# A change to a kernel

A Trainium2 kernel in Tile. Each change is traced through the code before it is run; then its result is given, and at the end why.

## The inputs

The reference program's inputs, by name, type and shape:

~~~text
x: float32 [16, 1024, 256]
adj: int32 [1024, 1024]
L0_gnn_W: float32 [256, 256]
L0_gnn_a: float32 [128]
L1_gnn_W: float32 [256, 256]
L1_gnn_a: float32 [512, 1]
L2_gnn_W: float32 [256, 256]
L2_gnn_a: float32 [4, 128]
L3_gnn_W: float32 [256, 256]
L3_gnn_a: float32 [512, 1]
~~~

## The kernel

This version passes the check below.

~~~python
import math
from contextlib import ExitStack
import concourse.bass as bass
import concourse.tile as tile
from concourse import mybir
from concourse._compat import with_exitstack
from concourse.masks import make_identity
F32 = mybir.dt.float32
BF16 = mybir.dt.bfloat16
I32 = mybir.dt.int32
U8 = mybir.dt.uint8
AF = mybir.ActivationFunctionType
ALU = mybir.AluOpType
AX = mybir.AxisListType
PSUM = bass.MemoryType.PSUM
P = 128
EPS = 1e-5
SHIFT = 60.0
EXP_SHIFT = math.exp(SHIFT)
STREAMS = 4
WBUFS = 19
PREPARATION = (0, 0, 1, 2, 3, 3, 4, 4, 5, 5, 5, 5, 6, 6, 7, 7, 8, 9)
LAYERS = [
    (4, 0.2, 0, 0),
    (1, 0.2, 0, 0),
    (4, 0.2, 128, 1),
    (1, 0.01, 0, 1),
]
@with_exitstack
def kernel_body(ctx: ExitStack, tc: tile.TileContext, x, adj, ws, avs, out):
    nc = tc.nc
    B, N, F = x.shape
    C = N // P
    K = F // P
    HALF = C // 2
    const = ctx.enter_context(tc.tile_pool(name="const", bufs=1))
    ident = const.tile([P, P], F32, name="ident")
    make_identity(nc, ident)
    neghalf = const.tile([P, C], F32, name="neghalf")
    nc.gpsimd.memset(neghalf, -0.5)
    half1 = const.tile([P, 1], F32, name="half1")
    nc.gpsimd.memset(half1, 0.5)
    ones = const.tile([P, P], F32, name="ones")
    nc.gpsimd.memset(ones, 1.0)
    masks = [const.tile([P, C, N], U8, name=f"mask{i}") for i in range(2)]
    wx = []
    for l, (H, _, _, _) in enumerate(LAYERS):
        wx.append(const.tile([P, K, F + 2 * H], F32, name=f"wx{l}"))
    nbias = [const.tile([P, 1], F32, name=f"nbias{l}") for l in range(len(LAYERS))]
    rbias = [const.tile([P, 1], F32, name=f"rbias{l}") for l in range(len(LAYERS))]
    with tc.tile_pool(name="wprep", bufs=2) as wp, tc.tile_pool(
        name="wpsum", bufs=2, space=PSUM
    ) as wps:
        for l, (H, slope, hs, _) in enumerate(LAYERS):
            D = F // H
            nc.sync.dma_start(out=wx[l][:, :, 0:F], in_=ws[l].rearrange("(k p) f -> p k f", p=P))
            a_bc = wp.tile([P, 2, H, D], F32, name="a_bc")
            for part in range(2):
                nc.scalar.dma_start(
                    out=a_bc[:, part],
                    in_=bass.AP(tensor=avs[l].tensor, offset=avs[l].offset + part * D,
                                ap=[[0, P], [hs, H], [1, D]]),
                )
            for k in range(K):
                for part in range(2):
                    prod = wp.tile([P, H, D], F32, name="prod")
                    nc.vector.tensor_mul(
                        prod, wx[l][:, k, 0:F].rearrange("p (h d) -> p h d", h=H), a_bc[:, part])
                    nc.vector.tensor_reduce(
                        wx[l][:, k, F + part * H:F + (part + 1) * H], prod, AX.X, ALU.add)
            sq = wp.tile([P, K, H], F32, name="sq")
            wd = wx[l][:, :, F + H:F + 2 * H]
            nc.vector.tensor_tensor(sq, wd, wd, op=ALU.mult)
            pn = wps.tile([P, H], F32, name="pn")
            for k in range(K):
                nc.tensor.matmul(pn, lhsT=ones, rhs=sq[:, k, :], start=(k == 0),
                                 stop=(k == K - 1))
            bound = wp.tile([P, 1], F32, name="bound")
            nc.vector.tensor_reduce(bound, pn, AX.X, ALU.max)
            nc.gpsimd.tensor_tensor(bound, bound, half1, op=ALU.pow)
            nc.vector.tensor_scalar(nbias[l], bound, -16.01 * slope, None, op0=ALU.mult)
            nc.vector.tensor_scalar(rbias[l], bound, -16.01 * (1.0 - slope), SHIFT,
                                    op0=ALU.mult, op1=ALU.add)
    with tc.tile_pool(name="mprep", bufs=2) as mp, tc.tile_pool(
        name="mpsum", bufs=2, space=PSUM
    ) as mps:
        identb = mp.tile([P, P], BF16, name="identb", bufs=1)
        nc.vector.tensor_copy(identb, ident)
        for ic in range(C):
            a_raw = mp.tile([P, N], I32, name="a_raw")
            nc.sync.dma_start(out=a_raw, in_=adj[ic * P:(ic + 1) * P, :])
            sgn = mp.tile([P, N], BF16, name="sgn")
            nc.vector.tensor_scalar(sgn, a_raw, -1.0, 1.0, op0=ALU.max, op1=ALU.min)
            pm = mps.tile([P, C, P], BF16, name="pm")
            for jc in range(C):
                nc.tensor.transpose(pm[:, jc, :], sgn[:, jc * P:(jc + 1) * P], identb)
            for m, op in ((0, ALU.is_gt), (1, ALU.not_equal)):
                nc.vector.tensor_scalar(masks[m][:, :, ic * P:(ic + 1) * P], pm, 0.0, None, op0=op)
    xpool = ctx.enter_context(tc.tile_pool(name="xpool", bufs=STREAMS))
    prep = ctx.enter_context(tc.tile_pool(name="prep", bufs=2))
    small = ctx.enter_context(tc.tile_pool(name="small", bufs=4))
    work = ctx.enter_context(tc.tile_pool(name="work", bufs=2))
    ps_g = ctx.enter_context(tc.tile_pool(name="ps_g", bufs=2, space=PSUM))
    ps_acc = ctx.enter_context(tc.tile_pool(name="ps_acc", bufs=2, space=PSUM))
    dram = ctx.enter_context(tc.tile_pool(name="dram", bufs=4, space=bass.MemoryType.DRAM))
    ps_p = ctx.enter_context(tc.tile_pool(name="ps_p", bufs=2, space=PSUM))
    L = len(LAYERS)
    steps = order_of_steps(B, L)
    xs = {}
    state = [dict() for _ in steps]
    def load(b):
        xs[b] = xpool.tile([P, C, F], F32, name="x")
        nc.sync.dma_start(out=xs[b], in_=x[b].rearrange("(c p) f -> p c f", p=P))
    def preparation(n):
        b, l = steps[n]
        H, slope, _, _ = LAYERS[l]
        D = F // H
        st = state[n]
        def stats(half):
            if half == 0:
                st["mv"] = small.tile([P, C, 2], F32, name="mv")
                st["bn"] = small.tile([P, C, 6], F32, name="bn")
            for c in range(half * HALF, (half + 1) * HALF):
                nc.vector.bn_stats(st["bn"][:, c, :], xs[b][:, c, :])
                nc.vector.bn_aggr(st["mv"][:, c, :], st["bn"][:, c, :])
            if half == 1:
                rstd = st["rstd"] = small.tile([P, C], F32, name="rstd")
                nc.gpsimd.tensor_scalar(rstd, st["mv"][:, :, 1], EPS, None, op0=ALU.add)
                nc.gpsimd.tensor_tensor(rstd, rstd, neghalf, op=ALU.pow)
                shift = st["shift"] = small.tile([P, C], F32, name="shift")
                nc.gpsimd.tensor_tensor(shift, st["mv"][:, :, 0], rstd, op=ALU.mult)
                nc.gpsimd.tensor_scalar(shift, shift, -1.0, None, op0=ALU.mult)
        def normalise(half):
            xn = st["xn", half] = prep.tile([P, HALF, F], F32, name="t4", bufs=3)
            for q in range(HALF):
                c = half * HALF + q
                nc.scalar.activation(xn[:, q, :], xs[b][:, c, :], AF.Identity,
                                     bias=st["shift"][:, c:c + 1], scale=st["rstd"][:, c:c + 1])
        def transpose(half, k):
            if k == 0:
                st["hT", half] = prep.tile([P, K, HALF * P], F32, name="hT")
            pt = ps_p.tile([P, HALF, P], F32, name="pp")
            for q in range(HALF):
                nc.tensor.transpose(pt[:, q, :], st["xn", half][:, q, k * P:(k + 1) * P], ident)
            nc.scalar.activation(st["hT", half][:, k, :], pt.rearrange("p q i -> p (q i)"),
                                 AF.Relu)
        def project(c):
            if c == 0:
                st["whx"] = prep.tile([P, C, H, D + 1], F32, name="whx", bufs=3)
                st["sd"] = small.tile([P, C, 2 * H], F32, name="sd")
            whx = st["whx"]
            half, q = divmod(c, HALF)
            pw = ps_p.tile([P, F + 2 * H], F32, name="pp")
            for k in range(K):
                nc.tensor.matmul(pw, lhsT=st["hT", half][:, k, q * P:(q + 1) * P],
                                 rhs=wx[l][:, k, :], start=(k == 0), stop=(k == K - 1))
            nc.scalar.activation(whx[:, c, :, D], pw[:, F + H:F + 2 * H], AF.Exp, bias=nbias[l],
                                 scale=slope)
            nc.scalar.activation(st["sd"][:, c, :], pw[:, F:F + 2 * H], AF.Copy)
            if H == 1:
                nc.scalar.activation(whx[:, c, 0, 0:D], pw[:, 0:D], AF.Copy,
                                     scale=whx[:, c, 0, D:D + 1])
            else:
                nc.scalar.activation(whx[:, c, :, 0:D],
                                     pw[:, 0:F].rearrange("p (h d) -> p h d", h=H), AF.Copy)
                nc.gpsimd.tensor_tensor(whx[:, c, :, 0:D], whx[:, c, :, 0:D],
                                        whx[:, c, :, D:D + 1].to_broadcast([P, H, D]),
                                        op=ALU.mult)
        def factors():
            sd = st["sd"]
            rcol = st["rcol"] = small.tile([P, C, H], F32, name="rcol")
            nc.scalar.activation(rcol, sd[:, :, H:2 * H], AF.Exp, bias=rbias[l],
                                 scale=1.0 - slope)
            gcol = st["gcol"] = small.tile([P, C, H], F32, name="gcol")
            nc.scalar.activation(gcol, sd[:, :, 0:H], AF.Exp, bias=rbias[l],
                                 scale=-(1.0 - slope))
            nc.gpsimd.tensor_scalar(gcol, gcol, EXP_SHIFT, None, op0=ALU.min)
        def rows():
            pt = ps_p.tile([C * H, P], F32, name="pp")
            nc.tensor.transpose(pt, st["gcol"].rearrange("p c h -> p (c h)"), ident)
            gT = small.tile([C * H, P], F32, name="gT", bufs=2)
            nc.scalar.activation(gT, pt, AF.Copy)
            st["grow"] = dram.tile([H, C, P], F32, name="grow")
            nc.sync.dma_start(out=st["grow"].rearrange("h c i -> c h i"), in_=gT)
        out = [lambda: stats(0), lambda: stats(1), lambda: normalise(0), lambda: normalise(1)]
        for half in range(2):
            out += [lambda half=half, k=k: transpose(half, k) for k in range(K)]
            out += [lambda c=c: project(c) for c in range(half * HALF, (half + 1) * HALF)]
        return list(zip(PREPARATION, out + [factors, rows], strict=True))
    def fetch(n, h):
        gs = state[n]["gs", h] = work.tile([P, N], F32, name="gs", bufs=2)
        nc.sync.dma_start(out=gs, in_=state[n]["grow"][h].rearrange("c i -> (c i)")
                          .partition_broadcast(P))
    def broadcast(n, h):
        g = state[n]["g", h] = ps_g.tile([P, N], F32, name="g")
        nc.scalar.activation(g, state[n]["gs", h], AF.Copy)
    def weights(n, h, jc):
        w = state[n]["w", h, jc] = work.tile([P, N], F32, name="w", bufs=WBUFS)
        nc.vector.scalar_tensor_tensor(w, state[n]["g", h], state[n]["rcol"][:, jc, h:h + 1],
                                       masks[LAYERS[steps[n][1]][3]][:, jc, :],
                                       op0=ALU.max, op1=ALU.mult)
    def aggregate(n, h, i0, per):
        H = LAYERS[steps[n][1]][0]
        D = F // H
        st = state[n]
        if h == 0 and i0 == 0:
            st["y"] = work.tile([P, C, H, D + 1], F32, name="y")
        acc = ps_acc.tile([P, per, D + 1], F32, name="acc")
        cols = P // 2 if H > 1 else P
        for q in range(per):
            for jc in range(C):
                for o in range((i0 + q) * P, (i0 + q + 1) * P, cols):
                    nc.tensor.matmul(acc[o % P:o % P + cols, q, :],
                                     lhsT=st["w", h, jc][:, o:o + cols],
                                     rhs=st["whx"][:, jc, h, :], start=(jc == 0),
                                     stop=(jc == C - 1))
        nc.scalar.activation(st["y"][:, i0:i0 + per, h, :], acc, AF.Copy)
    def finish(n):
        b, l = steps[n]
        H = LAYERS[l][0]
        D = F // H
        st = state[n]
        def views(half):
            s = slice(half * HALF, (half + 1) * HALF)
            return (xs[b][:, s, :].rearrange("p c (h d) -> p (c h) d", h=H),
                    st["y"][:, s, :, 0:D].rearrange("p c h d -> p (c h) d"),
                    st["r"][:, s, :].rearrange("p c h -> p (c h)"))
        def divide():
            st["r"] = small.tile([P, C, H], F32, name="r")
            nc.vector.reciprocal(st["r"], st["y"][:, :, :, D])
        def scaled(half):
            xh, yh, r = views(half)
            nc.gpsimd.tensor_tensor(yh, yh, r[:, :, None].to_broadcast([P, HALF * H, D]),
                                    op=ALU.mult)
            if l < L - 1:
                e = st["e", half] = prep.tile([P, HALF * H, D], F32, name="t4", bufs=3)
                nc.gpsimd.tensor_scalar(e, yh, 0.0, -3.0e38, op0=ALU.min, op1=ALU.max)
        def exponential(half):
            if l < L - 1:
                nc.scalar.activation(st["e", half], st["e", half], AF.Exp)
        def add(half):
            xh, yh, r = views(half)
            if l < L - 1:
                e = st["e", half]
                nc.vector.scalar_tensor_tensor(e, e, -1.0, yh, op0=ALU.add, op1=ALU.max)
                nc.gpsimd.tensor_add(xh, xh, e)
                return
            nc.vector.scalar_tensor_tensor(xh, yh, 0.0, xh, op0=ALU.max, op1=ALU.add)
            nc.sync.dma_start(
                out=out[b, half * HALF * P:(half + 1) * HALF * P, :].rearrange(
                    "(c p) f -> p c f", p=P), in_=xs[b][:, half * HALF:(half + 1) * HALF, :])
            if half == 1 and b + STREAMS < B:
                load(b + STREAMS)
        return [(0, divide), (0, lambda: scaled(0)), (1, lambda: scaled(1)),
                (1, lambda: exponential(0)), (2, lambda: exponential(1)),
                (2, lambda: add(0)), (3, lambda: add(1))]
    def groups(n):
        if LAYERS[steps[n][1]][0] == 1:
            return [(0, i, 1) for i in range(C)]
        return [(h, i, HALF) for h in range(LAYERS[steps[n][1]][0]) for i in (0, HALF)]
    tiles = [(n, h, jc) for n, (b, l) in enumerate(steps) for h in range(LAYERS[l][0])
             for jc in range(C)]
    place = {t: i for i, t in enumerate(tiles)}
    done = {"tiles": 0, "g": 0, "gs": 0, "free": 0, "prepared": 0, "wanted": 0}
    agenda = []
    def prepare(upto):
        while agenda and (agenda[0][0] <= upto or agenda[0][1] < done["wanted"]):
            _, n, piece, last = agenda.pop(0)
            piece()
            if last:
                done["prepared"] = n + 1
                fetch_heads()
    def plan(n, at):
        new = preparation(n)
        agenda.extend((at + k, n, piece, i == len(new) - 1) for i, (k, piece) in enumerate(new))
        agenda.sort(key=lambda a: a[:2])
    def fetch_heads():
        while done["gs"] < min(done["g"] + 2 * C, len(tiles)):
            n, h, _ = tiles[done["gs"]]
            if n >= done["prepared"]:
                break
            fetch(n, h)
            done["gs"] += C
    def emit_tiles(upto, must=False):
        while done["tiles"] < min(upto, len(tiles)):
            i = done["tiles"]
            while done["g"] <= min(i + C // 2, len(tiles) - 1):
                n, h, _ = tiles[done["g"]]
                if n >= done["prepared"]:
                    if i < done["g"] or not must:
                        break
                    done["wanted"] = n + 1
                    prepare(-1)
                broadcast(n, h)
                done["g"] += C
                fetch_heads()
            if i >= done["g"]:
                return
            weights(*tiles[i])
            done["tiles"] += 1
    for b in range(STREAMS):
        load(b)
    ready_at = [-1] * len(steps)
    last = {}
    for n, (b, l) in enumerate(steps):
        ready_at[n] = last.get(b % STREAMS, -9)
        last[b % STREAMS] = n
    for n in range(2):
        plan(n, -99)
        prepare(0)
    ending = []
    with tc.manual_schedule():
        for n in range(len(steps)):
            for k, (h, i0, per) in enumerate(groups(n)):
                if n + 2 < len(steps) and k == (0 if ready_at[n + 2] < n - 1 else 4):
                    plan(n + 2, 8 * n + k)
                emit_tiles(place[n, h, C - 1] + 1, must=True)
                aggregate(n, h, i0, per)
                if i0 + per == C:
                    done["free"] = place[n, h, C - 1] + 1
                while ending and ending[0][0] <= k:
                    ending.pop(0)[1]()
                prepare(8 * n + k)
                ahead = 4 if per > 1 else 2
                emit_tiles(min(done["tiles"] + ahead, done["free"] + WBUFS))
            for _, piece in ending:
                piece()
            ending = finish(n)
        for _, piece in ending:
            piece()
def order_of_steps(B, L):
    depth = B // STREAMS * L
    one = [[(k // L * STREAMS + s, k % L) for k in range(depth)] for s in range(STREAMS)]
    at = [0] * STREAMS
    turns = [0, 1, 2, 0, 3, 2] + [0, 1, 2, 3] * depth
    steps = []
    for s in turns:
        if at[s] < depth:
            steps.append(one[s][at[s]])
            at[s] += 1
    return steps
_OUT = ((16, 1024, 256), "float32")
def kernel(**inputs):
    import numpy as np
    import concourse.bacc as bacc
    from concourse.bass_utils import run_bass_kernel_spmd
    nc = bacc.Bacc("TRN2", target_bir_lowering=False, num_devices=1)
    arrays, aps = {}, {}
    for name, a in inputs.items():
        a = np.ascontiguousarray(a)
        arrays[f"in_{name}"] = a
        aps[name] = nc.dram_tensor(f"in_{name}", a.shape, mybir.dt.from_np(a.dtype),
                                   kind="ExternalInput").ap()
    out = nc.dram_tensor("out_0", _OUT[0], mybir.dt.from_np(np.dtype(_OUT[1])),
                         kind="ExternalOutput").ap()
    with tile.TileContext(nc) as tc:
        kernel_body(tc, aps["x"], aps["adj"], [aps[f"L{l}_gnn_W"] for l in range(4)],
                         [aps[f"L{l}_gnn_a"] for l in range(4)], out)
    r = run_bass_kernel_spmd(nc, [arrays], core_ids=[0])
    return r.results[0]["out_0"]
~~~

## The check

Each version is built for the chip and then run in the instruction-level simulator with its race detector on. The run must end, and the outputs must be finite and agree with the reference within bounds. A version can fail by a data race, a semaphore race, a deadlock, NaN or inf, wrong values, a read of memory that it has not written, or a refusal by the build. The simulator fills memory that was never written with NaN and refuses most reads of bytes that still belong to an earlier tile. Tile gives a tile its slot at its first write; tiles of one tag take their slots in the order in which the code first writes them, while other ready work may be reordered; a deadlock over slots is found when the kernel is built.

## Change 1, to the kernel above

~~~diff
--- before.py
+++ after.py
@@ -18,8 +18,11 @@
 SHIFT = 60.0
 EXP_SHIFT = math.exp(SHIFT)
 STREAMS = 4
-WBUFS = 19
-PREPARATION = (0, 0, 1, 2, 3, 3, 4, 4, 5, 5, 5, 5, 6, 6, 7, 7, 8, 9)
+WBUFS = 18
+PREPARATION = {
+    1: (0, (0, 0, 2, 3, 4, 4, 5, 5, 6, 6, 6, 6, 7, 7, 8, 8, 9, 10, 10, 12)),
+    4: (-4, (0, 0, 2, 3, 5, 5, 7, 7, 7, 7, 7, 7, 9, 9, 9, 9, 10, 11, 11, 13)),
+}
 LAYERS = [
     (4, 0.2, 0, 0),
     (1, 0.2, 0, 0),
@@ -96,7 +99,7 @@
                 nc.tensor.transpose(pm[:, jc, :], sgn[:, jc * P:(jc + 1) * P], identb)
             for m, op in ((0, ALU.is_gt), (1, ALU.not_equal)):
                 nc.vector.tensor_scalar(masks[m][:, :, ic * P:(ic + 1) * P], pm, 0.0, None, op0=op)
-    xpool = ctx.enter_context(tc.tile_pool(name="xpool", bufs=STREAMS))
+    xpool = ctx.enter_context(tc.tile_pool(name="xpool", bufs=STREAMS + 1))
     prep = ctx.enter_context(tc.tile_pool(name="prep", bufs=2))
     small = ctx.enter_context(tc.tile_pool(name="small", bufs=4))
     work = ctx.enter_context(tc.tile_pool(name="work", bufs=2))
@@ -109,7 +112,6 @@
     xs = {}
     state = [dict() for _ in steps]
     def load(b):
-        xs[b] = xpool.tile([P, C, F], F32, name="x")
         nc.sync.dma_start(out=xs[b], in_=x[b].rearrange("(c p) f -> p c f", p=P))
     def preparation(n):
         b, l = steps[n]
@@ -186,19 +188,31 @@
         for half in range(2):
             out += [lambda half=half, k=k: transpose(half, k) for k in range(K)]
             out += [lambda c=c: project(c) for c in range(half * HALF, (half + 1) * HALF)]
-        return list(zip(PREPARATION, out + [factors, rows], strict=True))
+        begin, at = PREPARATION[H]
+        begin = max(begin + 8 * (n - 2), ready[n])
+        return [(begin + k, piece) for k, piece in
+                zip(at, out + [factors, rows, lambda: fetch_heads(n + 1), lambda: None],
+                    strict=True)]
     def fetch(n, h):
-        gs = state[n]["gs", h] = work.tile([P, N], F32, name="gs", bufs=2)
+        gs = state[n]["gs", h] = work.tile([P, N], F32, name="gs", bufs=1)
         nc.sync.dma_start(out=gs, in_=state[n]["grow"][h].rearrange("c i -> (c i)")
                           .partition_broadcast(P))
     def broadcast(n, h):
         g = state[n]["g", h] = ps_g.tile([P, N], F32, name="g")
         nc.scalar.activation(g, state[n]["gs", h], AF.Copy)
-    def weights(n, h, jc):
-        w = state[n]["w", h, jc] = work.tile([P, N], F32, name="w", bufs=WBUFS)
-        nc.vector.scalar_tensor_tensor(w, state[n]["g", h], state[n]["rcol"][:, jc, h:h + 1],
-                                       masks[LAYERS[steps[n][1]][3]][:, jc, :],
-                                       op0=ALU.max, op1=ALU.mult)
+    def weights(n, h, t):
+        H, _, _, mask = LAYERS[steps[n][1]]
+        st = state[n]
+        w = work.tile([P, N], F32, name="w", bufs=WBUFS)
+        if H > 1:
+            parts = [(t, 0, N)]
+        else:
+            parts = [(t % HALF * 2 + i, t // HALF * (N // 2), N // 2) for i in range(2)]
+        for i, (jc, o, size) in enumerate(parts):
+            st["w", h, jc, o] = w[:, i * size:(i + 1) * size]
+            nc.vector.scalar_tensor_tensor(
+                st["w", h, jc, o], st["g", h][:, o:o + size], st["rcol"][:, jc, h:h + 1],
+                masks[mask][:, jc, o:o + size], op0=ALU.max, op1=ALU.mult)
     def aggregate(n, h, i0, per):
         H = LAYERS[steps[n][1]][0]
         D = F // H
@@ -207,11 +221,12 @@
             st["y"] = work.tile([P, C, H, D + 1], F32, name="y")
         acc = ps_acc.tile([P, per, D + 1], F32, name="acc")
         cols = P // 2 if H > 1 else P
+        origin = 0 if H > 1 else i0 // HALF * (N // 2)
         for q in range(per):
             for jc in range(C):
                 for o in range((i0 + q) * P, (i0 + q + 1) * P, cols):
                     nc.tensor.matmul(acc[o % P:o % P + cols, q, :],
-                                     lhsT=st["w", h, jc][:, o:o + cols],
+                                     lhsT=st["w", h, jc, origin][:, o - origin:o - origin + cols],
                                      rhs=st["whx"][:, jc, h, :], start=(jc == 0),
                                      stop=(jc == C - 1))
         nc.scalar.activation(st["y"][:, i0:i0 + per, h, :], acc, AF.Copy)
@@ -246,22 +261,26 @@
                 nc.gpsimd.tensor_add(xh, xh, e)
                 return
             nc.vector.scalar_tensor_tensor(xh, yh, 0.0, xh, op0=ALU.max, op1=ALU.add)
+        def store(half):
             nc.sync.dma_start(
                 out=out[b, half * HALF * P:(half + 1) * HALF * P, :].rearrange(
                     "(c p) f -> p c f", p=P), in_=xs[b][:, half * HALF:(half + 1) * HALF, :])
-            if half == 1 and b + STREAMS < B:
-                load(b + STREAMS)
+            after = by_last.index(b) + STREAMS + 1
+            if half == 1 and after < B:
+                allocate(after)
+                load(by_last[after])
         return [(0, divide), (0, lambda: scaled(0)), (1, lambda: scaled(1)),
                 (1, lambda: exponential(0)), (2, lambda: exponential(1)),
-                (2, lambda: add(0)), (3, lambda: add(1))]
+                (2, lambda: add(0)), (3, lambda: add(1))] + (
+                    [(4, lambda: store(0)), (5, lambda: store(1))] if l == L - 1 else [])
     def groups(n):
         if LAYERS[steps[n][1]][0] == 1:
             return [(0, i, 1) for i in range(C)]
         return [(h, i, HALF) for h in range(LAYERS[steps[n][1]][0]) for i in (0, HALF)]
-    tiles = [(n, h, jc) for n, (b, l) in enumerate(steps) for h in range(LAYERS[l][0])
-             for jc in range(C)]
+    tiles = [(n, h, t) for n, (b, l) in enumerate(steps) for h in range(LAYERS[l][0])
+             for t in range(C)]
     place = {t: i for i, t in enumerate(tiles)}
-    done = {"tiles": 0, "g": 0, "gs": 0, "free": 0, "prepared": 0, "wanted": 0}
+    done = {"tiles": 0, "g": 0, "gs": 0, "rows": 0, "free": 0, "prepared": 0, "wanted": 0}
     agenda = []
     def prepare(upto):
         while agenda and (agenda[0][0] <= upto or agenda[0][1] < done["wanted"]):
@@ -269,15 +288,15 @@
             piece()
             if last:
                 done["prepared"] = n + 1
-                fetch_heads()
-    def plan(n, at):
+    def plan(n):
         new = preparation(n)
-        agenda.extend((at + k, n, piece, i == len(new) - 1) for i, (k, piece) in enumerate(new))
+        agenda.extend((at, n, piece, i == len(new) - 1) for i, (at, piece) in enumerate(new))
         agenda.sort(key=lambda a: a[:2])
-    def fetch_heads():
-        while done["gs"] < min(done["g"] + 2 * C, len(tiles)):
+    def fetch_heads(below=0):
+        done["rows"] = max(done["rows"], below)
+        while done["gs"] < min(done["g"] + C, len(tiles)):
             n, h, _ = tiles[done["gs"]]
-            if n >= done["prepared"]:
+            if n >= done["rows"]:
                 break
             fetch(n, h)
             done["gs"] += C
@@ -298,26 +317,41 @@
                 return
             weights(*tiles[i])
             done["tiles"] += 1
+    first, last, ready = {}, {}, [0] * len(steps)
+    for n, (b, l) in enumerate(steps):
+        first.setdefault(b, n)
+        ready[n] = 8 * (last[b] + 1) + 4 if b in last else -99
+        last[b] = n
+    by_last = sorted(range(B), key=last.get)
+    def allocate(i):
+        xs[by_last[i]] = xpool.tile([P, C, F], F32, name="x")
+    for i in range(STREAMS + 1):
+        allocate(i)
     for b in range(STREAMS):
         load(b)
-    ready_at = [-1] * len(steps)
-    last = {}
-    for n, (b, l) in enumerate(steps):
-        ready_at[n] = last.get(b % STREAMS, -9)
-        last[b % STREAMS] = n
-    for n in range(2):
-        plan(n, -99)
-        prepare(0)
+    planned = 0
+    def plan_up_to(now):
+        nonlocal planned
+        while planned < len(steps) and (
+                planned < 2 or max(ready[planned], 8 * (planned - 2) - 4) <= now):
+            plan(planned)
+            planned += 1
+    plan_up_to(-99)
+    prepare(-1)
+    done["wanted"] = 2
+    prepare(-99)
     ending = []
     with tc.manual_schedule():
         for n in range(len(steps)):
+            if n == 1:
+                load(by_last[STREAMS])
             for k, (h, i0, per) in enumerate(groups(n)):
-                if n + 2 < len(steps) and k == (0 if ready_at[n + 2] < n - 1 else 4):
-                    plan(n + 2, 8 * n + k)
-                emit_tiles(place[n, h, C - 1] + 1, must=True)
+                plan_up_to(8 * n + k)
+                half = LAYERS[steps[n][1]][0] == 1
+                emit_tiles(place[n, h, HALF - 1 if half and i0 < HALF else C - 1] + 1, must=True)
                 aggregate(n, h, i0, per)
-                if i0 + per == C:
-                    done["free"] = place[n, h, C - 1] + 1
+                if i0 + per == C or (half and i0 + per == HALF):
+                    done["free"] = place[n, h, C - 1 if i0 + per == C else HALF - 1] + 1
                 while ending and ending[0][0] <= k:
                     ending.pop(0)[1]()
                 prepare(8 * n + k)
~~~

### Trace

1. The hunks in order.
 - Constants: `WBUFS` goes 19 to 18; `PREPARATION` becomes a start and 20 offsets per head count.
 - `xpool` goes from 4 to 5 slots; `load` no longer creates the tile.
 - `preparation` returns absolute times and adds `fetch_heads(n + 1)` and an empty marker; `gs` goes to `bufs=1`.
 - `weights` and `aggregate`: for H=1 a `w` tile holds two jc halves, keyed by `origin`.
 - `finish`: stores become separate pieces at 4 and 5, and allocate and load the fifth next batch.
 - `fetch_heads`, `plan_up_to`, `by_last`, `allocate` and the main loop: new times, early `free` for half steps.
 - Tag `t4` keeps `bufs=3`, `hT` 2, `pp` 2, `whx` 3, while the times of their writers move.

2. Sizes: B=16, N=1024, F=256, so C=8, K=2, HALF=4. Per partition `x` gains C·F·4 = 8192 bytes, `gs` loses 4096 and `w` loses 4096. The net is zero bytes, so SBUF space is unchanged. PSUM pools are untouched.

3. Do the strict zips match? `out` has 4 + 2·(2+4) = 16 pieces, plus factors, rows, fetch and marker = 20. Both offset tuples count 20. Closed.

4. Are the halved `w` tiles complete before use? For H=1, t=0..3 write jc 0..7 with o=0, and t=4..7 write jc 0..7 with o=512. Group i0=0 waits for `place[n, h, HALF - 1] + 1`, that is t=0..3, and reads columns 0..127 at origin 0. Group i0=4 reads origin 512 after t=7. Group i0=7 reads o=896, local 384..511. The 512-wide view holds it. `free` moves to t=3 only after i0=3, whose aggregate is already written. A tile i is emitted below `free + 18`, so its old slot's readers precede it. Closed.

5. Are the x tiles named before use? The turns give last steps 0:10, 2:12, 1:15, 3:17, 4:26, 6:28, so `by_last` starts 0,2,1,3,4,6. The first five are allocated up front, 0..3 are loaded at once, and 4 is loaded at n=1 and first used at step 14. Batch 6 is allocated by `store(1)` of batch 0 in step 11 at k=5; its preparation (step 16) begins at 8·14−4 = 108, step 13 k=4. Batch 5 follows batch 2 in step 13 and starts at 132. The last, batch 15, follows batch 9 (last step 47) in step 48 and is first needed for step 53. Closed.

6. Can the agenda leave a step unfetched? For n=6, begin is 36, rows and fetch fall at 47 and the marker at 49. At 48 the head is (48, 7), so `prepare(-1)` runs nothing, yet `gs` of step 6 was fetched at 47 and only the empty marker is missing. Step 63 starts at 500 and is alone in the agenda at 504, so `wanted` finishes it. The single `gs` slot is refilled only one head ahead, after the previous broadcast is written. Closed.

7. `hT`, two slots, where steps 3 and 4 overlap: (3,0) at 16, (4,0) at 17, (3,1) at 18 after projects 2 and 3 of step 3, (4,1) at 19 after projects 0..3 of step 4. Each writer finds earlier readers in code order. Closed for this tag.

8. `t4`, three slots, shared by `xn` and `e`. Step 3 is (0,1): ready = 8·(0+1)+4 = 12, H=1, begin max(8,12) = 12. Step 4 is (3,0): H=4, begin max(−4+16, −99) = 12. Both tuples put `normalise(0)` at +2 and `normalise(1)` at +3. So:
 - time 14: xn(3,0), xn(4,0);
 - time 15: xn(3,1), xn(4,1).
 The e tiles of step 0 were consumed by `add` at times 10 and 11, so these start with three free slots. xn(3,0) is read until its transposes at 16 (H=1 offset 4), xn(4,0) until 17 (offset 5), xn(3,1) until 18. The fourth tile, xn(4,1), is first written at 15 with three live ones, and the reader that frees the first comes later in the code.

9. Might other ready work go ahead and clear this one? xn(4,1) waits on ACT for the PE transposes of xn(3,0). At step 2 k=0 the PE first runs `aggregate(2,0,0)`. Its `w` tiles are 64..71, whose head was broadcast in step 1 once i reached 60, before time 15. Then the transposes need two `pp` slots, emptied by earlier ACT work. If the PE may run ahead of the stalled ACT write, this stall by itself resolves. Strict code order would already stop here.

10. What comes next on the tag? At step 2 k=0 the ending of step 1, batch 1 layer 0, calls `scaled(0)`, whose Pool write is the first write of e(1,0). It comes after xn(4,1) in tag order. With xn(4,1) in the slot of xn(3,0), the live three are xn(4,0), xn(3,1), xn(4,1). e(1,0) needs a release of xn(4,0) at 17 or xn(3,1) at 18.

11. At k=1 the code runs the ending before `prepare(17)`: `scaled(1)`, then `exponential(0)` on ACT. After it come, at 17, step 3's `project(0)` and `project(1)`, then step 4's `transpose(0, 0)` and `transpose(0, 1)`. The two projects take both `pp` slots; their ACT copies stand after `exponential(0)`. The Trainium skill's PSUM page says the ScalarE queue is strict FIFO.

12. Following the waits in that order:
 - `exponential(0)` on ACT waits for Pool to write e(1,0);
 - Pool waits for a `t4` slot, xn(4,0), freed by step 4's transposes on the PE;
 - those transposes need a `pp` slot, held by step 3's projects 0 and 1;
 - those are emptied by ACT copies behind `exponential(0)`.
 The other candidate, xn(3,1), is freed at 18, after more `pp` writes of the same tag, so it is behind the same wait. The cycle closes whichever slot is handed out, unless ACT work is moved across `exponential(0)`. The code sits inside `tc.manual_schedule()`, whose exact freedom to move work is not printed.

13. Is it a single early accident? Step 11 begins at 68: xn(11,0) at 70, xn(11,1) at 71, transposes at 73 and 75. Ending step 8 (layer 2) wants e at 72 and, before `prepare(73)`, a second e at 73. That is four live tiles again. So the three slots are oversubscribed in later steps too. For contrast, with the old offsets a plan at k=4 puts xn at 5 and 6, transposes at 7 and 9; at 9 only xn(1), e(0) and e(1) are live, which is three.

14. Weighing: keys, x slots, `gs`, `hT` and space close. The `t4` tag needs a fourth slot at time 15, and at time 17 the waits form a ring over ACT, Pool and PE. A slot cycle of this kind is met when the kernel is built, before any value exists. The forecast is a deadlock; the only escape is free reordering of ACT work inside the manual schedule.

Verdict before the run: it deadlocks (chance of passing: 6 in 100).

### Result

The version deadlocked.

~~~text
DeadlockException: Deadlock detected!
Tile t4_2143 (needed by I-2144, InstTensorScalarPtr from kernel.py::252) is waiting for a slot of tag 't4' (without tag= or offset=, a tile's tag is its name) of pool 'prep' (bufs=3); all of that tag's slots are held by t4_1972, t4_2051, t4_2056.
Tile gs_2265 (needed by I-2266, InstDMACopy from kernel.py::198) is waiting for a slot of tag 'gs' (without tag= or offset=, a tile's tag is its name) of pool 'work' (bufs=1); all of that tag's slots are held by gs_2063.
Tile pp_2251 (needed by I-2252, InstMatmult from kernel.py::146) is waiting for a slot of tag 'pp' (without tag= or offset=, a tile's tag is its name) of pool 'ps_p' (bufs=2); all of that tag's slots are held by pp_2238, pp_2244.
If the tiles on a line above must be live at the same time, raise bufs= for their tag or give some of them another tag.
  line 390, in kernel: with tile.TileContext(nc) as tc:
~~~

## Trying a fix

Steps 10 to 12 found it: t4_2143 is the exponential tile behind the three held slots of bufs=3, and pp_2251 waits on pp_2238 and pp_2244. Steps 3 and 4 both begin at 12; a repair must stagger them, since no spare 4096-byte slot is evident.

~~~diff
--- before.py
+++ after.py
@@ -318,8 +318,8 @@
             weights(*tiles[i])
             done["tiles"] += 1
-    first, last, ready = {}, {}, [0] * len(steps)
+    first, last, ready = {}, {}, [-99] * len(steps)
     for n, (b, l) in enumerate(steps):
         first.setdefault(b, n)
-        ready[n] = 8 * (last[b] + 1) + 4 if b in last else -99
+        ready[n] = max(8 * (last[b] + 1) + 4 if b in last else -99, ready[n - 1] + 4)
         last[b] = n
     by_last = sorted(range(B), key=last.get)
~~~

Step 4 now begins at 16, so its xn tiles appear at 18 and 19, after step 3's tiles are transposed; times 16 to 19 need at most three slots. Every other begin stays the same, and no memory is added. In ordinary H=4 steps the second e waits for transposes at the same time, but ACT is not blocked there. The risk is another tag's ring or an undiscovered fault in the new head or store timing. Chance of passing: 86 in 100.

The patched version passed the check.

The run confirms that the stagger ends the ring with three `t4` slots; the patched version was not run on a chip. It cures the fault and gives up only the overlap of steps 3 and 4 at 12 to 15. "a repair must stagger them" is too strong: separate tags with three `xn` and two `e` slots, paid for by two `w` slots, could also close it, untested; the fourth `xn` tile would still wait at time 15, as `t4_2056` did before it got its slot.

## Why change 1 failed

The rule that decides the case is that a tag's tiles take slots in write order; it is stated under "The check". A slot count that is exceeded in code order becomes a deadlock only when the instruction that frees the slot itself waits, directly or through other waits, for the instruction that needs the slot. Here that wait went through tag `pp` and the ScalarE queue. The first kernel also kept `bufs=3`, but after the first two it planned one preparation per step, at group 0 or 4, so step 3 began at 12 and step 4 at 16.

On a chip. The build stops while the instructions are being ordered, so no program exists and nothing reaches a chip.

The trace in hindsight. Steps 8 to 12 decided it, and their counts hold: both preparations begin at 12, and step 4's first two transposes fall at 17.

Step 9's conditional and step 12's caveat rested on the unprinted freedom of `tc.manual_schedule()`. The result bears on both: `t4_2056` holds a slot, so the stall at time 15 did resolve, and `pp_2238` and `pp_2244` are still held, so the ScalarE copies that empty them did not move past `exponential(0)`.

Step 13's four tiles at time 73 are still there in the patched version, where step 11 still begins at 68 and the tag still has three slots. That version passes: the second e waits for step 11's transposes, while `exponential(0)` works on the first e, which has its slot, so ScalarE can still empty `pp`. The excess alone was not the fault.

To carry over. When a change moves the times at which pipeline pieces write or read their tiles, recount the live tiles of every shared tag in write order. Where the count exceeds the slots, check whether the instruction that frees a slot waits for the one that needs it, be it by data, by engine order or through another tag's slots.
